# Per-slot layer-norm tail of the expert phase: variance-plus-epsilon step, target index copy, and the order of the last normalisations

A Trainium2 kernel in raw Bass, reviewed for correctness before it was run.

## The reference

~~~python
import numpy as np
import jax
import jax.numpy as jnp
def _softmax(x, axis=-1):
    return jax.nn.softmax(x, axis=axis)
def _gelu(x):
    return jax.nn.gelu(x, approximate=True)
def _silu(x):
    return jax.nn.silu(x)
def _sigmoid(x):
    return jax.nn.sigmoid(x)
def _layernorm(x, axis=-1, eps=1e-05):
    m = jnp.mean(x, axis=axis, keepdims=True)
    v = jnp.var(x, axis=axis, keepdims=True)
    return (x - m) / jnp.sqrt(v + eps)
def _scatter_add(tgt, idx, src, axis=0):
    return tgt.at[idx].add(src)
def _segment_sum(src, seg, n):
    return jax.ops.segment_sum(src, seg, n)
kernel_name = 'mk_seq_postln_d1_jaxref_r4_1a34f2'
def setup_inputs(seed: int=0):
    np.random.seed(seed)
    _w = jnp.asarray
    def _L0_attn_setup():
        import jax, jax.numpy as jnp
        import numpy as np
        B, S, D, H = (2, 512, 256, 16)
        DK = D // H
        THETA = 10000.0
        def _rope_tables(seq_len, d_k, theta):
            pos = jnp.arange(seq_len, dtype=jnp.float32)
            dim = jnp.arange(0, d_k, 2, dtype=jnp.float32)
            inv_freq = 1.0 / theta ** (dim / d_k)
            angle = pos[:, None] * inv_freq[None, :]
            angle = jnp.repeat(angle, 2, axis=-1)
            return (jnp.cos(angle), jnp.sin(angle))
        def _apply_rope(x, cos, sin):
            x1 = x[..., ::2]
            x2 = x[..., 1::2]
            x_perm = jnp.stack([-x2, x1], axis=-1).reshape(x.shape)
            return x * cos + x_perm * sin
        key = jax.random.key(seed)
        ks = jax.random.split(key, 5)
        std = np.sqrt(2.0 / (D + D)).astype(np.float32)
        return {'x': jax.random.normal(ks[0], (B, S, D), dtype=jnp.float32), 'Wq': jax.random.normal(ks[1], (D, D), dtype=jnp.float32) * std, 'Wk': jax.random.normal(ks[2], (D, D), dtype=jnp.float32) * std, 'Wv': jax.random.normal(ks[3], (D, D), dtype=jnp.float32) * std, 'Wo': jax.random.normal(ks[4], (D, D), dtype=jnp.float32) * std}
    _L0_attn_in = _L0_attn_setup()
    def _L0_ffn_setup():
        import jax, jax.numpy as jnp
        import numpy as np
        H = 256
        I = 512
        E = 8
        B, S = (2, 1024)
        EPS = 1e-05
        INIT = 0.02
        def _layernorm(x, w, b):
            mu = jnp.mean(x, axis=-1, keepdims=True)
            var = jnp.mean(jnp.square(x - mu), axis=-1, keepdims=True)
            return (x - mu) * jax.lax.rsqrt(var + EPS) * w + b
        key = jax.random.key(seed)
        ks = jax.random.split(key, 9)
        return {'hidden_states': jax.random.normal(ks[0], (B, S, H), jnp.float32), 'ln_w': jnp.ones((H,), jnp.float32), 'ln_b': jnp.zeros((H,), jnp.float32), 'router_w': jax.random.normal(ks[1], (H, E), jnp.float32) * INIT, 'gate_w': jax.random.normal(ks[2], (E, H, I), jnp.float32) * INIT, 'up_w': jax.random.normal(ks[3], (E, H, I), jnp.float32) * INIT, 'down_w': jax.random.normal(ks[4], (E, I, H), jnp.float32) * INIT, 'sh_gate': jax.random.normal(ks[5], (H, I), jnp.float32) * INIT, 'sh_up': jax.random.normal(ks[6], (H, I), jnp.float32) * INIT, 'sh_down': jax.random.normal(ks[7], (I, H), jnp.float32) * INIT}
    _L0_ffn_in = _L0_ffn_setup()
    _d = {'L0_attn_x': _L0_attn_in['x'], 'L0_attn_Wq': _L0_attn_in['Wq'], 'L0_attn_Wk': _L0_attn_in['Wk'], 'L0_attn_Wv': _L0_attn_in['Wv'], 'L0_attn_Wo': _L0_attn_in['Wo'], 'L0_ffn_ln_w': _L0_ffn_in['ln_w'], 'L0_ffn_ln_b': _L0_ffn_in['ln_b'], 'L0_ffn_router_w': _L0_ffn_in['router_w'], 'L0_ffn_gate_w': _L0_ffn_in['gate_w'], 'L0_ffn_up_w': _L0_ffn_in['up_w'], 'L0_ffn_down_w': _L0_ffn_in['down_w'], 'L0_ffn_sh_gate': _L0_ffn_in['sh_gate'], 'L0_ffn_sh_up': _L0_ffn_in['sh_up'], 'L0_ffn_sh_down': _L0_ffn_in['sh_down']}
    _x0 = _d['L0_attn_x']
    _d['L0_attn_x'] = jax.random.normal(jax.random.fold_in(jax.random.key(seed), 1), (4, 1024, 256), dtype=_x0.dtype)
    del _x0
    return _d
def reference(L0_attn_x, L0_attn_Wq, L0_attn_Wk, L0_attn_Wv, L0_attn_Wo, L0_ffn_ln_w, L0_ffn_ln_b, L0_ffn_router_w, L0_ffn_gate_w, L0_ffn_up_w, L0_ffn_down_w, L0_ffn_sh_gate, L0_ffn_sh_up, L0_ffn_sh_down):
    def _L0_attn_ref(x, Wq, Wk, Wv, Wo):
        import jax, jax.numpy as jnp
        import numpy as np
        B, S, D, H = (2, 512, 256, 16)
        DK = D // H
        THETA = 10000.0
        def _rope_tables(seq_len, d_k, theta):
            pos = jnp.arange(seq_len, dtype=jnp.float32)
            dim = jnp.arange(0, d_k, 2, dtype=jnp.float32)
            inv_freq = 1.0 / theta ** (dim / d_k)
            angle = pos[:, None] * inv_freq[None, :]
            angle = jnp.repeat(angle, 2, axis=-1)
            return (jnp.cos(angle), jnp.sin(angle))
        def _apply_rope(x, cos, sin):
            x1 = x[..., ::2]
            x2 = x[..., 1::2]
            x_perm = jnp.stack([-x2, x1], axis=-1).reshape(x.shape)
            return x * cos + x_perm * sin
        seq_len = x.shape[-2]
        def split_heads(t):
            return t.reshape(*t.shape[:-1], H, DK).swapaxes(-3, -2)
        Q = split_heads(jnp.einsum('bsd,od->bso', x, Wq))
        K = split_heads(jnp.einsum('bsd,od->bso', x, Wk))
        V = split_heads(jnp.einsum('bsd,od->bso', x, Wv))
        cos, sin = _rope_tables(seq_len, DK, THETA)
        Q = _apply_rope(Q, cos, sin)
        K = _apply_rope(K, cos, sin)
        scale = 1.0 / np.sqrt(DK).astype(np.float32)
        logits = jnp.einsum('bhnd,bhmd->bhnm', Q, K) * scale
        causal = jnp.tril(jnp.ones((seq_len, seq_len), dtype=bool))
        logits = jnp.where(causal, logits, -jnp.inf)
        probs = jax.nn.softmax(logits, axis=-1)
        attn = jnp.einsum('bhnm,bhmd->bhnd', probs, V)
        attn = attn.swapaxes(-3, -2).reshape(*x.shape[:-1], D)
        return jnp.einsum('bsd,od->bso', attn, Wo)
    def _L0_ffn_ref(hidden_states, ln_w, ln_b, router_w, gate_w, up_w, down_w, sh_gate, sh_up, sh_down):
        import jax, jax.numpy as jnp
        import numpy as np
        H = 256
        I = 512
        E = 8
        B, S = (2, 1024)
        EPS = 1e-05
        INIT = 0.02
        def _layernorm(x, w, b):
            mu = jnp.mean(x, axis=-1, keepdims=True)
            var = jnp.mean(jnp.square(x - mu), axis=-1, keepdims=True)
            return (x - mu) * jax.lax.rsqrt(var + EPS) * w + b
        b, s, h = hidden_states.shape
        normed = _layernorm(hidden_states, ln_w, ln_b)
        xf = normed.reshape(-1, h)
        logits = xf @ router_w
        top_idx = jnp.argmax(logits, axis=-1)
        top_score = jax.nn.sigmoid(jnp.max(logits, axis=-1))
        def body(acc, ew):
            g, u, d, e = ew
            w = jnp.where(top_idx == e, top_score, 0.0)[:, None]
            xe = xf * w
            hmid = jax.nn.silu(xe @ g) * (xe @ u)
            return (acc + hmid @ d, None)
        routed, _ = jax.lax.scan(body, jnp.zeros_like(xf), (gate_w, up_w, down_w, jnp.arange(E)))
        shared = jax.nn.silu(xf @ sh_gate) * (xf @ sh_up) @ sh_down
        moe_out = (routed + shared).reshape(b, s, h)
        return hidden_states + moe_out
    x = L0_attn_x
    x = _layernorm(x + _L0_attn_ref(x, L0_attn_Wq, L0_attn_Wk, L0_attn_Wv, L0_attn_Wo), axis=-1)
    x = _layernorm(x + _L0_ffn_ref(x, L0_ffn_ln_w, L0_ffn_ln_b, L0_ffn_router_w, L0_ffn_gate_w, L0_ffn_up_w, L0_ffn_down_w, L0_ffn_sh_gate, L0_ffn_sh_up, L0_ffn_sh_down), axis=-1)
    return x
_drawn_inputs = setup_inputs
def setup_inputs(seed=0):
    import zlib
    import numpy as np
    out = dict(_drawn_inputs(seed))
    spreads = {'L0_ffn_ln_w': (1.0, 0.6), 'L0_ffn_ln_b': (0.0, 0.8)}
    factors = {'L0_ffn_router_w': 8.0,
     'L0_ffn_gate_w': 8.0,
     'L0_ffn_up_w': 8.0,
     'L0_ffn_down_w': 8.0,
     'L0_ffn_sh_gate': 4.632,
     'L0_ffn_sh_up': 4.541,
     'L0_ffn_sh_down': 4.569}
    for name, (base, spread) in spreads.items():
        noise = np.random.default_rng([zlib.crc32(name.encode()), seed]).standard_normal(out[name].shape)
        drawn = base * np.exp(spread * noise) if base else spread * noise
        out[name] = jnp.asarray(drawn.astype(out[name].dtype))
    for name, factor in factors.items():
        out[name] = (out[name] * factor).astype(out[name].dtype)
    return out
~~~

## The kernel before

This version passed the check below.

Parts that the change does not touch are left out, as marked.

~~~python
from contextlib import ExitStack
import itertools
import concourse.bass as bass
from concourse import mybir
import numpy as np
F32 = mybir.dt.float32
BF16 = mybir.dt.bfloat16
I32 = mybir.dt.int32
ALU = mybir.AluOpType
ACT = mybir.ActivationFunctionType
X = mybir.AxisListType.X
P = 128
BATCH, SEQ, D = 4, 1024, 256
HEADS = 16
DK = D // HEADS
TOKENS = BATCH * SEQ
DC = D // P
BLOCK = 512
BT = BLOCK // P
BLOCKS = TOKENS // BLOCK
TILES = TOKENS // P
SEQ_TILES = SEQ // P
GROUP = 4
GROUPS = HEADS // GROUP
UNITS = BATCH * GROUPS
GD = GROUP * DK
THETA = 10000.0
EPS = 1e-5
NEG = -3.0e38
PARTS = 3
K_PART = [0, 0, 1, 1, 0, 2]
Q_PART = [0, 1, 0, 1, 2, 0]
ROWS = DK * len(K_PART)
ROWS_MAX = ROWS + PARTS
EXPERTS = 8
INNER = 512
IC = INNER // P
REGION = TOKENS + P
HALF = P // 2
SPLITS = 5
FULLS = 31
LISTED = FULLS + SPLITS - 1
SLOTS = FULLS + SPLITS
SPLIT_FROM = 16
RECORD = D + 16
SQUARE = 32
def wait(eng, semaphore, value):
    if not isinstance(value, int) or value > 0:
        eng.wait_ge(semaphore, value)
def stand(eng, marker):
    eng.sem_inc(marker, 1)
class Bufs:
    def __init__(self, nc, ctx):
        self.nc, self.ctx = nc, ctx
    def sb(self, name, shape, dtype=F32):
        return self.ctx.enter_context(self.nc.sbuf_tensor(name, shape, dtype))
    def ps(self, name, shape, dtype=F32):
        return self.ctx.enter_context(self.nc.psum_tensor(name, shape, dtype))
    def sem(self, name):
        return self.ctx.enter_context(self.nc.semaphore(name))
class Unit:
    RING = 3
# ... lines 63 to 74 left out
OWN_STEPS = 8
# ... lines 76 to 111 left out
class Maxima:
    BANKS = 3
    def __init__(self, nc, early, b, scratch, ident):
# ... lines 115 to 137 left out
        self.normed = b.sem("normed")
        self.pool_stood, self.dve_stood = b.sem("pool_stood_a"), b.sem("dve_stood_a")
        self.max_ps = None
    def bank(self, kind, u, n):
# ... lines 142 to 202 left out
    def reduce(self, dve, u, which):
# ... lines 204 to 206 left out
        for n in which:
# ... lines 208 to 211 left out
            if chunk == t // BT and heads == 1:
                wait(dve, self.piece_reduced, self.PIECES * u.i + n - 3)
                stand(dve, self.dve_stood)
                nc.vector.tensor_tensor_reduce(
                    self.masked_out[:, n % 6, :keys], self.bank("piece", u.i, n)[:, :keys],
# ... lines 217 to 228 left out
    def split_neg(self, pool, u):
# ... lines 230 to 234 left out
        wait(pool, self.neg_loaded, 16 * PARTS * u.i)
        stand(pool, self.pool_stood)
        nc.gpsimd.tensor_copy(neg_parts[:, 0], neg_max[:]).then_inc(self.neg_split, 1)
        pool.wait_ge(self.neg_split, n + 1)
        nc.gpsimd.tensor_tensor(neg_rest[:], neg_max[:], neg_parts[:, 0], ALU.subtract).then_inc(self.neg_split, 1)
        pool.wait_ge(self.neg_split, n + 2)
        stand(pool, self.pool_stood)
        nc.gpsimd.tensor_copy(neg_parts[:, 1], neg_rest[:]).then_inc(self.neg_split, 1)
        pool.wait_ge(self.neg_split, n + 3)
# ... lines 244 to 258 left out
def project(nc, io, keep, scratch):
    v_all, m, qk_ps = keep["v_all"], keep["maxima"], keep["qk_ps"]
    first, second = Unit.number(0), Unit.number(1)
    PAIRS = 2 * BLOCKS
    RING = 4
    LATE = 8
# ... lines 265 to 268 left out
    with ExitStack() as ctx:
# ... lines 270 to 294 left out
        stored = [b.sem(f"stored{r}") for r in range(RING)]
        dve_stood, pool_stood = b.sem("dve_stood"), b.sem("pool_stood")
        x_cols = io["x_cols"].rearrange("(c p) t -> p c t", p=P)
        block = ctx.enter_context(nc.Block(no_gpsimd_drain=True))
# ... lines 299 to 493 left out
class Front:
    RANKS = P
    QUAD = 32
    VEC_STEPS = 17
    CONSTS = 15
    def __init__(self, nc, io, keep, scratch, b):
# ... lines 500 to 525 left out
        self.rstd = b.sb("rstd", [P, BT])
        self.minus_half = b.sb("minus_half", [P, BT])
        self.top = b.sb("top", [P, BT])
        self.score = b.sb("score", [P, 2, BT])
# ... lines 530 to 566 left out
        self.row_tails_set, self.sum_tails_set = b.sem("row_tails_set"), b.sem("sum_tails_set")
        self.dve_stood, self.pool_stood = b.sem("dve_stood"), b.sem("pool_stood")
        self.front_ps = self.route_ps = None
    def turn_out(self, dve, u, c):
# ... lines 571 to 575 left out
        self.nc.vector.transpose(self.out_t[:], self.out_sb[:]).then_inc(self.out_turned, 1)
    def normalise(self, dve, u, c):
        if u.i < 0:
            return
# ... lines 580 to 671 left out
    def take_moments(self, dve, i, source):
# ... lines 673 to 675 left out
        self.link(dve, i, last)
        stand(dve, self.dve_stood)
        for t in range(BT):
            last = nc.vector.bn_aggr(self.moments[:, t], self.stats[:, t])
# ... lines 680 to 755 left out
    def make_rstd(self, pool, i, which):
        nc = self.nc
        k = 2 * i + which
        pool.wait_ge(self.moments_made, k + 1)
        stand(pool, self.pool_stood)
        nc.gpsimd.tensor_scalar(self.var_eps[:], self.moments[:, :, 1], EPS, None, ALU.add).then_inc(self.pool_step, 1)
        pool.wait_ge(self.pool_step, k + 1)
        nc.gpsimd.tensor_tensor(self.rstd[:], self.var_eps[:], self.minus_half[:], ALU.pow).then_inc(self.rstd_made, 1)
    def make_consts(self, pool):
        nc = self.nc
        nc.gpsimd.memset(self.minus_half[:], -0.5).then_inc(self.const_step, 1)
        nc.gpsimd.memset(self.ones[:], 1.0).then_inc(self.const_step, 1)
        nc.gpsimd.memset(self.before[:], 1.0).then_inc(self.const_step, 1)
# ... lines 769 to 784 left out
    def fill_tails(self, sp):
        sp.wait_ge(self.const_step, self.CONSTS)
        for e in range(EXPERTS):
            first = slice(e * REGION, e * REGION + P)
            sp.dma_start(self.scratch["rows"][first], self.tail_row[:, :D]).then_inc(self.row_tails_set, 16)
            sp.dma_start(self.scratch["sums"][first], self.tail_row[:]).then_inc(self.sum_tails_set, 16)
    def start_vector(self, dve):
        nc = self.nc
# ... lines 793 to 809 left out
def attend(nc, io, keep, scratch):
    ident, v_all, m, f = keep["ident"], keep["v_all"], keep["maxima"], keep["front"]
    heads_stored, out_copied, out_turned = f.heads_stored, f.out_copied, f.out_turned
    OPEN = {"turn_heads": (UNITS - 2, 8), "times_wo": (UNITS - 2, 9), "norm": (UNITS - 1, 0), "scale": (UNITS - 1, 3),
            "turn_xf": (UNITS - 1, 7), "route": (UNITS - 1, 9)}
    RING = Unit.RING
    steps, places = m.steps, m.places
    STEPS = len(steps)
    DIAGONAL = [s for s, (c, mt, _) in enumerate(steps) if mt >= BT * c]
    k_stack, q_stack, normed = m.k_stack, m.q_stack, m.normed
    with ExitStack() as ctx:
# ... lines 821 to 827 left out
        pv_done = b.sem("pv_done")
        pool_stood = m.pool_stood
        f.front_ps, f.route_ps = m.max_ps[:, :DC], m.max_ps[:, 0]
        block = ctx.enter_context(nc.Block(no_gpsimd_drain=True))
# ... lines 832 to 941 left out
        def _(dve):
            def step(u):
                for s in range(STEPS):
                    if s == 2:
                        f.turn_out(dve, u.ahead(-1), 1)
                    if s == 4:
                        f.normalise(dve, u.ahead(-1), 1)
                    if s == 6:
                        f.turn_out(dve, u, 0)
                    if s == 7:
                        f.normalise(dve, u, 0)
                    if s == OWN_STEPS:
                        m.combine(dve, u.ahead(1))
# ... lines 955 to 974 left out
        def _(pool):
            for r in range(RING):
                nc.gpsimd.memset(v_ones[:, r], 1.0).then_inc(v_filled, 1)
            def group_v(u):
# ... lines 979 to 981 left out
                pool.wait_ge(v_filled, min(u.i + 1, RING))
                stand(pool, pool_stood)
                nc.gpsimd.tensor_copy(v_ones[:, u.slot, :, :, :DK],
                                      v_all[:, u.i].rearrange("p t (h d) -> p t h d", h=GROUP)).then_inc(v_grouped, 1)
            def drop_later_keys(u, s):
                c, mt, n0 = steps[s]
                pool.wait_ge(exp_done, 2 * (STEPS * u.i + s) + 2)
                stand(pool, pool_stood)
                tile = probs[:, s % RING, :, n0:n0 + P]
                nc.gpsimd.affine_select(out=tile, in_=tile, compare_op=ALU.is_ge, fill=0.0, base=0,
# ... lines 992 to 994 left out
                    if s in DIAGONAL:
                        drop_later_keys(u, s)
                    if s == 8:
                        group_v(u.ahead(1))
                    if s == 9:
                        m.split_neg(pool, u.ahead(1))
                        if u.i == 0:
                            pool.wait_ge(m.neg_split, 4 * 2)
                            f.make_consts(pool)
                    if (u.i, s) == OPEN["norm"]:
                        f.make_rstd(pool, 0, 0)
                    if (u.i, s) == OPEN["scale"]:
                        f.make_rstd(pool, 0, 1)
            group_v(Unit.number(0))
            each_unit(step)
def by_batch(eng, step):
    step(0)
    with eng.Fori(1, BATCH - 1) as batch:
        step(batch)
    step(BATCH - 1)
def feed(nc, io, keep, scratch, out):
    ident, wo_t, gate_w, up_w, down_w = keep["ident"], keep["wo_t"], keep["gate"], keep["up"], keep["down"]
    f = keep["front"]
    ROW_RING, SUM_RING = 4, 3
    sh_gate, sh_up, x1, xf_t, place_i = f.sh_gate, f.sh_up, f.x1, f.xf_t, f.place_i
    token, rstd, minus_half, counts = f.token, f.rstd, f.minus_half, f.counts
    region_i, slot_i, ones_e = f.region_i, f.slot_i, f.ones_e
    row_tails_set, sum_tails_set = f.row_tails_set, f.sum_tails_set
    ffn_in, up_done, added = f.ffn_in, f.up_done, f.added
    dve_stood, pool_stood = f.dve_stood, f.pool_stood
    xf_made, xf_t_kept, placed = f.xf_made, f.xf_t_kept, f.placed
    row_made, token_used = f.row_made, f.token_used
    rows_scattered, sums_scattered, row = f.rows_scattered, f.sums_scattered, f.row
    with ExitStack() as ctx:
        b = Bufs(nc, ctx)
        sh_down = b.sb("sh_down_sb", [P, IC, D])
        total = b.sb("total", [P, 2, BT, RECORD])
        silu = b.sb("silu", [P, 2, INNER])
        hidden_t = b.sb("hidden_t", [P, 2, INNER])
        shared_t = b.sb("shared_t", [P, IC, BLOCK])
        region = b.sb("region", [P, EXPERTS])
        last_base = b.sb("last_base", [P, EXPERTS])
        from_start = b.sb("from_start", [P, EXPERTS])
        ceil_i = b.sb("ceil_i", [P, EXPERTS], I32)
        tiles = b.sb("tiles", [P, EXPERTS])
        ends = b.sb("ends", [P, EXPERTS])
        starts = b.sb("starts", [P, EXPERTS])
        slot = b.sb("slot", [P, LISTED])
        begun = b.sb("begun", [P, LISTED, EXPERTS])
        owner = b.sb("owner", [P, LISTED])
        base = b.sb("base", [P, LISTED])
        bases = b.sb("bases", [P, LISTED, EXPERTS])
        owner_i = b.sb("owner_i", [P, LISTED], I32)
        source_i = b.sb("source_i", [P, LISTED], I32)
        odd_ends = b.sb("odd_ends", [P, EXPERTS])
        extra = b.sb("extra", [P, 1])
        half = b.sb("half", [P, 2 * SPLITS])
        half_base = b.sb("half_base", [P, 2 * SPLITS])
        half_owner = b.sb("half_owner", [P, 2 * SPLITS])
        is_extra = b.sb("is_extra", [P, 2 * SPLITS])
        of_extra = b.sb("of_extra", [P, SPLITS - 1, 2])
        half_source_i = b.sb("half_source_i", [P, 2 * SPLITS], I32)
        half_owner_i = b.sb("half_owner_i", [P, 2 * SPLITS], I32)
        rows = b.sb("rows_in", [P, ROW_RING, D])
        sums = b.sb("sums_in", [P, SUM_RING, RECORD])
        rows_t = f.out_sb[:].rearrange("p (o d) -> p o d", o=2)
        target_i = b.sb("target_i", [P, 2], I32)
        final = f.out_t[:].rearrange("p (o d) -> p o d", o=2)
        slot_stats = b.sb("slot_stats", [P, 6])
        slot_moments = b.sb("slot_moments", [P, 2, 2])
        slot_var = b.sb("slot_var", [P, 1])
        slot_rstd = b.sb("slot_rstd", [P, 2])
        front_ps = b.ps("front_ps", [P, DC, BLOCK])
        gate_ps = b.ps("gate_ps", [P, 2, INNER])
        up_ps = b.ps("up_ps", [P, 2, INNER])
        hidden_ps = b.ps("hidden_ps", [P, INNER])
        down_ps = b.ps("down_ps", [P, D])
        table_step, tables_made, sources_made = b.sem("table_step"), b.sem("tables_made"), b.sem("sources_made")
        halves_made = b.sem("halves_made")
        split_turned, split_kept = b.sem("split_turned"), b.sem("split_kept")
        down_copied = [b.sem("down_copied0"), b.sem("down_copied1")]
        down_now = f.x1
        rows_in = [b.sem(f"rows_in{r}") for r in range(ROW_RING)]
        sums_in = [b.sem(f"sums_in{r}") for r in range(SUM_RING)]
        rows_turned, total_zeroed = b.sem("rows_turned"), b.sem("total_zeroed")
        targets_made, slot_stats_made, slot_moments_made = (
            b.sem("targets_made"), b.sem("slot_stats_made"), b.sem("slot_moments_made"))
        slot_var_made, slot_rstd_made, final_made = (
            b.sem("slot_var_made"), b.sem("slot_rstd_made"), b.sem("final_made"))
        out_stored = [b.sem("out_stored0"), b.sem("out_stored1")]
        gate_done, silu_made, hidden_made = b.sem("gate_done"), b.sem("silu_made"), b.sem("hidden_made")
        down_done = b.sem("down_done")
        down_in = b.sem("sh_down_in")
        f.front_ps, f.route_ps = front_ps, hidden_ps
        block = ctx.enter_context(nc.Block(no_gpsimd_drain=True))
        gate_copied, up_copied, act_stood = b.sem("gate_copied"), b.sem("up_copied"), b.sem("act_stood")
        gate_now = f.heads
        up_now = f.res[:].rearrange("p o t d -> p o (t d)").rearrange("p o (c n) -> p o c n", c=DC)
        def block_down(i, t):
            second = t == 1 or (t == BT - 1 and isinstance(i, int) and i == BLOCKS - 1)
            return hidden_ps[:, D:] if second else down_ps[:]
        def is_split(j):
            return SPLIT_FROM <= j < SPLIT_FROM + SPLITS
        def full_of(j):
            return j if j < SPLIT_FROM else j - SPLITS
        def slot_of(w):
            return w if w < SPLIT_FROM else w + SPLITS
        def copies(j):
            return sum(2 if is_split(k) else 1 for k in range(j + 1))
        def weights_free(eng, done, j):
            if is_split(j) or is_split(j - 1) or is_split(j - 2):
                eng.wait_ge(done, TILES + j)
            elif j >= 2:
                eng.wait_ge(done, TILES + j - 1)
        def rows_loads(j):
            return sum(P // SQUARE * (2 if is_split(k) else 1) for k in range(j % ROW_RING, j + 1, ROW_RING))
        def sums_loads(j):
            return sum(2 if is_split(k) else 1 for k in range(j % SUM_RING, j + 1, SUM_RING))
        def slot_down(j):
            return front_ps[:, 1, :D] if j % 2 else down_ps[:]
        @block.sync
        def _(sp):
            sp.dma_start(sh_down[:], io["sh_down"].rearrange("(c p) n -> p c n", p=P)).then_inc(down_in, 16)
            sp.wait_ge(f.heads_stored[0], 16 * GROUP * (UNITS - 1))
            sp.wait_ge(f.heads_stored[1], 16 * GROUP * (UNITS - 1))
            def step(batch):
                if not (isinstance(batch, int) and batch == 0):
                    f.load(sp, 2 * batch + 1, batch, 1)
                if not (isinstance(batch, int) and batch == BATCH - 1):
                    f.load(sp, 2 * batch + 2, batch + 1, 0)
                if isinstance(batch, int) and batch == 0:
                    f.store_heads(sp, Unit.number(UNITS - 1), 1)
                    sp.wait_ge(f.heads_stored[0], 16 * GROUP * UNITS)
                    sp.wait_ge(f.heads_stored[1], 16 * GROUP * UNITS)
            by_batch(sp, step)
            def load_rows(j):
                if j >= SLOTS:
                    return
                if j >= ROW_RING:
                    sp.wait_ge(rows_turned, j - ROW_RING + 1)
                if is_split(j):
# ... lines 1136 to 1151 left out
            def load_sums(j):
                if j >= SLOTS:
                    return
                if j >= SUM_RING:
                    sp.wait_ge(added, TILES + j - SUM_RING + 1)
                    sp.wait_ge(targets_made, j - SUM_RING + 1)
                if is_split(j):
                    for h in range(2):
                        k = 2 * (j - SPLIT_FROM) + h
                        start = sp.value_load(half_source_i[0:1, k:k + 1], min_val=0, max_val=EXPERTS * REGION - P)
                        sp.dma_start(sums[h * HALF:(h + 1) * HALF, j % SUM_RING],
                                     scratch["sums"][bass.ds(start, HALF)]).then_inc(sums_in[j % SUM_RING], 16)
                    return
                w = full_of(j)
                start = sp.value_load(source_i[0:1, w:w + 1], min_val=0, max_val=EXPERTS * REGION - P)
                sp.dma_start(sums[:, j % SUM_RING], scratch["sums"][bass.ds(start, P)]).then_inc(
                    sums_in[j % SUM_RING], 16)
            sp.wait_ge(sources_made, 1)
            for odd in range(2):
# ... lines 1171 to 1175 left out
            for j in range(2):
                load_sums(j)
            for j in range(SLOTS):
                if j + ROW_RING == SPLIT_FROM:
                    sp.wait_ge(halves_made, 1)
# ... lines 1181 to 1183 left out
        def _(pe):
# ... lines 1185 to 1229 left out
            def expert_gate(j):
                if j >= SLOTS:
                    return
                pe.wait_ge(rows_turned, j + 1)
# ... lines 1234 to 1246 left out
            def expert_up(j):
                if j >= SLOTS:
                    return
                pe.wait_ge(hidden_made, TILES + j - 1)
# ... lines 1251 to 1321 left out
            by_batch(pe, step)
            for j in range(SLOTS):
                expert_gate(j + 1)
                turn_split(j)
# ... lines 1326 to 1328 left out
        def _(act):
# ... lines 1330 to 1333 left out
            def copy_gate(j):
                if j >= SLOTS:
                    return
                weights_free(act, gate_done, j)
                if is_split(j):
                    act.wait_ge(halves_made, 1)
                    for h in range(2):
                        k = 2 * (j - SPLIT_FROM) + h
                        e = act.value_load(half_owner_i[0:1, k:k + 1], min_val=0, max_val=EXPERTS - 1)
                        stand(act, act_stood)
                        nc.scalar.copy(gate_now[:, h], gate_w[:, e]).then_inc(gate_copied, 1)
                    return
                w = full_of(j)
                e = act.value_load(owner_i[0:1, w:w + 1], min_val=0, max_val=EXPERTS - 1)
                stand(act, act_stood)
                nc.scalar.copy(gate_now[:, w % 2], gate_w[:, e]).then_inc(gate_copied, 1)
            def keep_split(j):
# ... lines 1351 to 1354 left out
            def copy_down(j):
# ... lines 1356 to 1360 left out
                if j > SPLIT_FROM:
                    act.wait_ge(down_done, TILES + j)
                stand(act, act_stood)
                nc.scalar.copy(down_now[:, 0], down_w[:, e]).then_inc(down_copied[0], 1)
            def load_weights(e):
# ... lines 1366 to 1398 left out
            by_batch(act, step)
            for j in range(SLOTS):
                if j + 1 < SLOTS:
                    copy_down(j)
                    make_silu(BLOCKS, j + 1)
# ... lines 1404 to 1406 left out
        def _(dve):
# ... lines 1408 to 1425 left out
            def turn_rows(j):
                if j >= SLOTS:
                    return
                dve.wait_ge(rows_in[j % ROW_RING], 16 * rows_loads(j))
# ... lines 1430 to 1432 left out
            def copy_up(j):
                if j >= SLOTS:
                    return
                weights_free(dve, up_done, j)
                if is_split(j):
                    for h in range(2):
                        k = 2 * (j - SPLIT_FROM) + h
                        e = dve.value_load(half_owner_i[0:1, k:k + 1], min_val=0, max_val=EXPERTS - 1)
                        stand(dve, dve_stood)
                        nc.vector.tensor_copy(up_now[:, h], up_w[:, e]).then_inc(up_copied, 1)
                    return
                w = full_of(j)
                e = dve.value_load(owner_i[0:1, w:w + 1], min_val=0, max_val=EXPERTS - 1)
                stand(dve, dve_stood)
                nc.vector.tensor_copy(up_now[:, w % 2], up_w[:, e]).then_inc(up_copied, 1)
            count = [0]
# ... lines 1449 to 1482 left out
            def copy_down(j):
# ... lines 1484 to 1487 left out
                if j > SPLIT_FROM:
                    dve.wait_ge(down_done, TILES + j)
                stand(dve, dve_stood)
                nc.vector.tensor_copy(down_now[:, 1], down_w[:, e]).then_inc(down_copied[1], 1)
            def make_halves(part):
# ... lines 1493 to 1513 left out
                    chain(nc.vector.tensor_scalar(half[:], half[:], extra[:], None, ALU.min))
                if part == 4:
                    chain(nc.vector.tensor_tensor(begun[:, :2 * SPLITS], odd_starts[:].unsqueeze(1).to_broadcast(wide),
                                                  half[:].unsqueeze(2).to_broadcast(wide), ALU.is_le))
                    chain(nc.vector.tensor_tensor(bases[:, :2 * SPLITS], begun[:, :2 * SPLITS],
                                                  half_last[:].unsqueeze(1).to_broadcast(wide), ALU.mult))
                    chain(nc.vector.tensor_reduce(half_base[:], bases[:, :2 * SPLITS], X, ALU.max))
                    chain(nc.vector.tensor_reduce(half_owner[:], begun[:, :2 * SPLITS], X, ALU.add))
                if part == 5:
                    chain(nc.vector.tensor_scalar(half_owner[:], half_owner[:], -1.0, 0.0, ALU.add, ALU.max))
                    chain(nc.vector.tensor_copy(of_extra[:, :, 0], base[:, FULLS:]))
                    chain(nc.vector.tensor_scalar(of_extra[:, :, 1], base[:, FULLS:], float(HALF), None, ALU.add))
                    marked = is_extra[:, :2 * SPLITS - 2].rearrange("p (s h) -> p s h", h=2)
                    chain(nc.vector.tensor_tensor(of_extra[:], of_extra[:], marked, ALU.mult))
                if part == 6:
                    pairs = of_extra[:].rearrange("p s h -> p (s h)")
                    chain(nc.vector.tensor_tensor(half_base[:, :2 * SPLITS - 2], half_base[:, :2 * SPLITS - 2], pairs, ALU.add))
                    marked = is_extra[:, :2 * SPLITS - 2].rearrange("p (s h) -> p s h", h=2)
                    chain(nc.vector.tensor_tensor(of_extra[:], marked, owner[:, FULLS:].unsqueeze(2).to_broadcast(
                        [P, SPLITS - 1, 2]), ALU.mult))
                    chain(nc.vector.tensor_tensor(half_owner[:, :2 * SPLITS - 2], half_owner[:, :2 * SPLITS - 2], pairs, ALU.add))
                if part == 7:
                    chain(nc.vector.tensor_copy(half_source_i[:], half_base[:]))
                    nc.vector.tensor_copy(half_owner_i[:], half_owner[:]).then_inc(halves_made, 1)
                    dve.wait_ge(halves_made, 1)
            def block_step(i, odd, batch, nxt, after):
                def front(part):
                    if nxt is not None:
                        part(dve, i + 1, nxt, 1 - odd)
                front(f.add_heads)
                if nxt is not None:
                    times_up(i, 0)
                front(f.norm_first)
                if nxt is not None:
                    times_up(i, 1)
                front(f.scale_second)
                times_up(i, 2)
                times_up(i, 3)
                front(f.shift_second)
                add_shared(i, 0, odd, batch)
                if nxt is None:
                    turn_rows(0)
                add_shared(i, 1, odd, batch)
                if after is not None:
                    f.turn_heads(dve, i + 2, after, odd)
                add_shared(i, 2, odd, batch)
                front(f.choose)
                front(f.make_score)
                add_shared(i, 3, odd, batch)
                if nxt is None:
                    turn_rows(1)
                    times_up(BLOCKS, 0)
                    copy_up(1)
                front(f.find_place)
            def step(batch):
                last = isinstance(batch, int) and batch == BATCH - 1
                block_step(2 * batch, 0, batch, batch, None if last else batch + 1)
                if last:
                    make_tables()
                    dve.wait_ge(tables_made, 1)
                    dve.wait_ge(keep["weights_in"], 16 * 2 * EXPERTS)
                    copy_up(0)
                block_step(2 * batch + 1, 1, batch, *[None if last else batch + 1] * 2)
            def add_sum(j):
                dve.wait_ge(down_done, TILES + j + 1)
                dve.wait_ge(sums_in[j % SUM_RING], 16 * sums_loads(j))
                if j >= 2:
                    dve.wait_ge(out_stored[j % 2], 16 * (j // 2))
                nc.vector.tensor_tensor(final[:, j % 2], slot_down(j), sums[:, j % SUM_RING, :D],
                                        ALU.add).then_inc(added, 1)
                nc.vector.tensor_copy(target_i[:, j % 2:j % 2 + 1],
                                      sums[:, j % SUM_RING, D:D + 1]).then_inc(targets_made, 1)
                dve.wait_ge(added, TILES + j + 1)
                if j >= 1:
                    dve.wait_ge(slot_moments_made, j)
                nc.vector.bn_stats(slot_stats[:], final[:, j % 2]).then_inc(slot_stats_made, 1)
                dve.wait_ge(slot_stats_made, j + 1)
                stand(dve, dve_stood)
                nc.vector.bn_aggr(slot_moments[:, j % 2], slot_stats[:]).then_inc(slot_moments_made, 1)
            def normalise(j):
                dve.wait_ge(slot_rstd_made, j + 1)
                dve.wait_ge(slot_moments_made, j + 1)
                nc.vector.tensor_scalar(final[:, j % 2], final[:, j % 2], slot_moments[:, j % 2, 0:1],
                                        slot_rstd[:, j % 2:j % 2 + 1], ALU.subtract, ALU.mult).then_inc(final_made, 1)
            dve.wait_ge(total_zeroed, 1)
            f.make_score(dve, 0, 0, 0)
            f.turn_heads(dve, 1, 0, 1)
            f.turn_out(dve, Unit.number(UNITS - 1), 1)
            f.normalise(dve, Unit.number(UNITS - 1), 1)
            by_batch(dve, step)
            for j in range(SLOTS):
                turn_rows(j + 2)
                if j + 1 < SLOTS:
                    times_up(BLOCKS, j + 1)
                if j >= 1:
                    normalise(j - 1)
                copy_up(j + 2)
                copy_down(j + 1)
                add_sum(j)
                make_halves(j - 2)
            normalise(SLOTS - 1)
        @block.gpsimd
        def _(pool):
            def scatter_rows(i, odd):
                pool.wait_ge(placed, i + 1)
                pool.wait_ge(row_made, i + 1)
                stand(pool, pool_stood)
                for t in range(BT):
                    nc.gpsimd.indirect_dma_start(
                        scratch["rows"], bass.IndirectOffsetOnAxis(place_i[:, odd, t:t + 1], 0),
                        row[:, odd, t], None).then_inc(rows_scattered[odd], 16)
            def scatter_sums(i, odd, tiles=range(BT)):
                pool.wait_ge(token_used, i + 1)
                for t in tiles:
                    pool.wait_ge(added, BT * i + t + 1)
                    stand(pool, pool_stood)
                    nc.gpsimd.indirect_dma_start(
                        scratch["sums"], bass.IndirectOffsetOnAxis(place_i[:, odd, t:t + 1], 0),
                        total[:, odd, t], None).then_inc(sums_scattered[odd], 16)
            def front(i, odd):
                f.make_rstd(pool, i, 0)
                f.make_rstd(pool, i, 1)
                if not isinstance(i, int) or i >= 2:
                    scatter_sums(i - 2, odd)
                if isinstance(i, int) and i == BLOCKS - 1:
                    scatter_sums(i - 1, 1 - odd, range(BT - 1))
                scatter_rows(i, odd)
            def step(batch):
                front(2 * batch + 1, 1)
                if not (isinstance(batch, int) and batch == BATCH - 1):
                    front(2 * batch + 2, 0)
            def make_slot_rstd(j):
                pool.wait_ge(slot_moments_made, j + 1)
                nc.gpsimd.tensor_scalar(slot_var[:], slot_moments[:, j % 2, 1:2], EPS, None,
                                        ALU.add).then_inc(slot_var_made, 1)
                if j >= 2:
                    pool.wait_ge(final_made, j - 1)
                pool.wait_ge(slot_var_made, j + 1)
                nc.gpsimd.tensor_tensor(slot_rstd[:, j % 2:j % 2 + 1], slot_var[:], minus_half[:, 0:1],
                                        ALU.pow).then_inc(slot_rstd_made, 1)
            def scatter_out(j):
                pool.wait_ge(final_made, j + 1)
                pool.wait_ge(targets_made, j + 1)
                if j >= 1:
                    pool.wait_ge(out_stored[(j - 1) % 2], 16 * ((j - 1) // 2 + 1))
                nc.gpsimd.indirect_dma_start(
                    out, bass.IndirectOffsetOnAxis(target_i[:, j % 2:j % 2 + 1], 0),
                    final[:, j % 2], None).then_inc(out_stored[j % 2], 16)
            nc.gpsimd.memset(total[:, :, :, D:], 0.0).then_inc(total_zeroed, 1)
            pool.wait_ge(row_tails_set, 16 * EXPERTS)
            pool.wait_ge(sum_tails_set, 16 * EXPERTS)
            scatter_rows(0, 0)
            by_batch(pool, step)
            scatter_sums(BLOCKS - 2, 0, range(BT - 1, BT))
            scatter_sums(BLOCKS - 1, 1)
            for j in range(SLOTS):
                if j >= 1:
                    scatter_out(j - 1)
                make_slot_rstd(j)
            scatter_out(SLOTS - 1)
            pool.wait_ge(out_stored[0], 16 * ((SLOTS + 1) // 2))
            pool.wait_ge(out_stored[1], 16 * (SLOTS // 2))
def layer(nc, io, out):
    scratch = {
        "qk": [nc.dram_tensor(f"{n}_parts", [UNITS, PARTS, GD, SEQ], BF16).ap() for n in "qk"],
        "heads": nc.dram_tensor("heads_rows", [UNITS, 2, BLOCK, GD], F32).ap(),
        "rows": nc.dram_tensor("expert_rows", [EXPERTS * REGION, D], F32).ap(),
        "sums": nc.dram_tensor("expert_sums", [EXPERTS * REGION, RECORD], F32).ap(),
    }
    with ExitStack() as ctx:
        b = Bufs(nc, ctx)
        keep = {
            "ident": b.sb("ident", [P, P]),
            "wo_t": b.sb("wo_t", [P, DC, D]),
            "weights_in": b.sem("weights_in"),
            "down_in": b.sem("down_in"),
        }
        with ExitStack() as early_ctx:
            early = Bufs(nc, early_ctx)
            keep["maxima"] = Maxima(nc, early, b, scratch, keep["ident"])
            keep["qk_ps"] = early.ps("qk_ps", [P, 2, 2, BLOCK])
        keep["gate"] = b.sb("gate_sb", [P, EXPERTS, DC, INNER])
        keep["up"] = b.sb("up_sb", [P, EXPERTS, DC, INNER])
        shared = b.sb("v_then_down", [P, TOKENS * D // P])
        keep["v_all"] = shared[:].rearrange("p (u t e) -> p u t e", u=UNITS, t=SEQ_TILES)
        keep["down"] = shared[:].rearrange("p (e c d) -> p e c d", e=EXPERTS, c=IC)
        with ExitStack() as banks_ctx:
            keep["maxima"].max_ps = Bufs(nc, banks_ctx).ps("max_ps", [P, Maxima.BANKS, BLOCK])
            project(nc, io, keep, scratch)
            keep["front"] = Front(nc, io, keep, scratch, b)
            attend(nc, io, keep, scratch)
        feed(nc, io, keep, scratch, out)
_INPUTS = {
    "x": "L0_attn_x", "Wq": "L0_attn_Wq", "Wk": "L0_attn_Wk", "Wv": "L0_attn_Wv", "Wo": "L0_attn_Wo",
    "ln_w": "L0_ffn_ln_w", "ln_b": "L0_ffn_ln_b", "router_w": "L0_ffn_router_w", "gate_w": "L0_ffn_gate_w",
    "up_w": "L0_ffn_up_w", "down_w": "L0_ffn_down_w", "sh_gate": "L0_ffn_sh_gate", "sh_up": "L0_ffn_sh_up",
    "sh_down": "L0_ffn_sh_down",
}
def kernel(**inputs):
    from concourse import bacc
    from concourse.bass_utils import run_bass_kernel_spmd
    arrays = {name: np.ascontiguousarray(inputs[given]) for name, given in _INPUTS.items()}
    shape = arrays["x"].shape
    arrays["x"] = arrays["x"].reshape(TOKENS, D)
    order = rope_order()
    arrays["x_cols"] = np.ascontiguousarray(arrays["x"].T)
    arrays["Wq"] = np.ascontiguousarray(arrays["Wq"][order].T)
    arrays["Wk"] = np.ascontiguousarray(arrays["Wk"][order].T)
    arrays["Wv"] = np.ascontiguousarray(arrays["Wv"].T)
# ... lines 1723 to 1725 left out
    io = {name: nc.dram_tensor(f"in_{name}", a.shape, mybir.dt.from_np(a.dtype), kind="ExternalInput").ap()
          for name, a in arrays.items()}
    out = nc.dram_tensor("out", [TOKENS + P, D], F32, kind="ExternalOutput").ap()
# ... lines 1729 to 1732 left out
~~~

## The change

In the expert phase each slot's rows are summed, normalised and scattered to the output. The change moves the variance-plus-epsilon add from GpSimd to VectorE, straight after `bn_aggr`, so that GpSimd only has the power to compute. It gives `slot_var` one column per slot parity and delays the copy of the target index until after the statistics that the critical path needs. In the last trips, the call that normalises slot `SLOTS - 2` moves to the end of trip 34, still before the last slot's sum.

~~~diff
--- before.py
+++ after.py
@@ -1061,9 +1061,9 @@
         target_i = b.sb("target_i", [P, 2], I32)
         final = f.out_t[:].rearrange("p (o d) -> p o d", o=2)
         slot_stats = b.sb("slot_stats", [P, 6])
         slot_moments = b.sb("slot_moments", [P, 2, 2])
-        slot_var = b.sb("slot_var", [P, 1])
+        slot_var = b.sb("slot_var", [P, 2])
         slot_rstd = b.sb("slot_rstd", [P, 2])
         front_ps = b.ps("front_ps", [P, DC, BLOCK])
         gate_ps = b.ps("gate_ps", [P, 2, INNER])
         up_ps = b.ps("up_ps", [P, 2, INNER])
@@ -1580,17 +1580,20 @@
                 if j >= 2:
                     dve.wait_ge(out_stored[j % 2], 16 * (j // 2))
                 nc.vector.tensor_tensor(final[:, j % 2], slot_down(j), sums[:, j % SUM_RING, :D],
                                         ALU.add).then_inc(added, 1)
-                nc.vector.tensor_copy(target_i[:, j % 2:j % 2 + 1],
-                                      sums[:, j % SUM_RING, D:D + 1]).then_inc(targets_made, 1)
                 dve.wait_ge(added, TILES + j + 1)
                 if j >= 1:
                     dve.wait_ge(slot_moments_made, j)
                 nc.vector.bn_stats(slot_stats[:], final[:, j % 2]).then_inc(slot_stats_made, 1)
                 dve.wait_ge(slot_stats_made, j + 1)
                 stand(dve, dve_stood)
                 nc.vector.bn_aggr(slot_moments[:, j % 2], slot_stats[:]).then_inc(slot_moments_made, 1)
+                dve.wait_ge(slot_moments_made, j + 1)
+                nc.vector.tensor_scalar(slot_var[:, j % 2:j % 2 + 1], slot_moments[:, j % 2, 1:2], EPS, None,
+                                        ALU.add).then_inc(slot_var_made, 1)
+                nc.vector.tensor_copy(target_i[:, j % 2:j % 2 + 1],
+                                      sums[:, j % SUM_RING, D:D + 1]).then_inc(targets_made, 1)
             def normalise(j):
                 dve.wait_ge(slot_rstd_made, j + 1)
                 dve.wait_ge(slot_moments_made, j + 1)
                 nc.vector.tensor_scalar(final[:, j % 2], final[:, j % 2], slot_moments[:, j % 2, 0:1],
@@ -1604,14 +1607,16 @@
             for j in range(SLOTS):
                 turn_rows(j + 2)
                 if j + 1 < SLOTS:
                     times_up(BLOCKS, j + 1)
-                if j >= 1:
+                if 1 <= j < SLOTS - 1:
                     normalise(j - 1)
                 copy_up(j + 2)
                 copy_down(j + 1)
                 add_sum(j)
                 make_halves(j - 2)
+                if j == SLOTS - 2:
+                    normalise(j)
             normalise(SLOTS - 1)
         @block.gpsimd
         def _(pool):
             def scatter_rows(i, odd):
@@ -1642,15 +1647,13 @@
                 front(2 * batch + 1, 1)
                 if not (isinstance(batch, int) and batch == BATCH - 1):
                     front(2 * batch + 2, 0)
             def make_slot_rstd(j):
-                pool.wait_ge(slot_moments_made, j + 1)
-                nc.gpsimd.tensor_scalar(slot_var[:], slot_moments[:, j % 2, 1:2], EPS, None,
-                                        ALU.add).then_inc(slot_var_made, 1)
                 if j >= 2:
                     pool.wait_ge(final_made, j - 1)
                 pool.wait_ge(slot_var_made, j + 1)
-                nc.gpsimd.tensor_tensor(slot_rstd[:, j % 2:j % 2 + 1], slot_var[:], minus_half[:, 0:1],
+                stand(pool, pool_stood)
+                nc.gpsimd.tensor_tensor(slot_rstd[:, j % 2:j % 2 + 1], slot_var[:, j % 2:j % 2 + 1], minus_half[:, 0:1],
                                         ALU.pow).then_inc(slot_rstd_made, 1)
             def scatter_out(j):
                 pool.wait_ge(final_made, j + 1)
                 pool.wait_ge(targets_made, j + 1)
~~~

## The check

The check is the build for the chip, then a run in the instruction-level simulator with its race detector on. The run must end, and the outputs must be finite and agree with the reference within bounds. The ways it can end:

A. it passes
B. a data race: two accesses to the same memory (SBUF, PSUM or DRAM) that nothing orders, a PSUM bank conflict among them
C. a semaphore race: a wait that different increments can meet, or an increment or clear that is not ordered with a wait and can change what the wait sees
D. deadlock or hang: instructions wait on each other for ever, whether the build finds the cycle, the simulator stops, or the run times out
E. NaN or inf turns up in an output or on the way
F. wrong values: finite, but they differ from the reference by more than the check allows
G. a read of memory that was never written or still holds another tile's data, or an access out of bounds
H. the build refuses the kernel: no space, an operand or instruction that the hardware rules do not allow, or a check of the builder such as low-precision accumulation
I. the chip stops the program with an error

## The review, before the run

Numbers used: SLOTS = 36, so the last trips are j = 34 and j = 35.

**Normalise order and count (riskiest).** The loop now calls `normalise(j - 1)` for j = 1..34, which covers slots 0..33. The new tail `if j == SLOTS - 2: normalise(j)` covers slot 34, and the final call covers slot 35. That makes 36 calls in ascending order, so `final_made` still means "slots 0..n-1 done".

**Deadlock at the tail.**
- DVE's `normalise(34)` needs `slot_rstd_made` >= 35, from Pool trip 34.
- That trip first runs `scatter_out(33)`, which needs `final_made` >= 34. `normalise(33)` supplies it earlier in DVE trip 34.
- It also needs `targets_made` >= 34, from `add_sum(33)`, and `out_stored[0]` >= 16*17, from slots 0, 2, ..., 32.
- `make_slot_rstd(34)` needs `final_made` >= 33 and `slot_var_made` >= 35. The latter comes from `add_sum(34)`, which precedes `normalise(34)` on DVE.
- `add_sum(35)` waits for `out_stored[1]` >= 16*17. The 17th odd scatter is slot 33, already issued.
- `times_up(BLOCKS, 35)` and `copy_down(35)` are called in trip 34 before the new wait, so PE is not starved. No cycle.

**Steady state.** DVE trip j waits for `slot_rstd_made` >= j. Pool trip j-1 supplies it, needing from DVE nothing later than `normalise(j-2)` and `add_sum(j-1)`, both from DVE trip j-1, and otherwise the completion of a scatter that Pool issued in an earlier trip. Closed.

**`slot_var`.**
- DVE writes column j%2 after `dve.wait_ge(slot_moments_made, j + 1)`. Pool reads it after `pool.wait_ge(slot_var_made, j + 1)`.
- The column is reused at j+2. Before `add_sum(j+2)`, DVE has passed `normalise(j+1)`, which waited for `slot_rstd_made` >= j+2, so Pool's read for slot j is finished. For j+2 = 35 the moved `normalise(34)` gives the same guarantee.

**`slot_moments`.** Pool no longer reads it. The new DVE read for slot j-2 is ordered before `bn_aggr` for j through `slot_var_made` and `slot_rstd_made`. The scalar read in `normalise(j-2)` is ordered through `final_made`, `scatter_out(j-2)`, `make_slot_rstd(j-1)` and `slot_rstd_made`. Both chains hold at j = 35.

**`slot_rstd`.** Pool overwrites column j%2 only after `pool.wait_ge(final_made, j - 1)`, so `normalise(j-2)` has read it. Unchanged.

**`final`.** `normalise(34)` directly follows `add_sum(34)`. The sum, `bn_stats` and `bn_aggr` have each been waited for by then. Reuse by `add_sum(35)` is guarded by `out_stored[1]`.

**`target_i` and `sums`.** The copy moves to the end of `add_sum`. It still follows the `out_stored[j % 2]` wait that frees `target_i` and the `sums_in` wait that fills its source. `load_sums` still waits for both `added` and `targets_made`, and `scatter_out` still waits for `targets_made`. Later increments only delay SP; nothing left in `add_sum(j)` depends on the load being delayed.

**Semaphores.** `slot_var_made` now has one incrementing engine, DVE, with 36 increments, and one waiter, Pool, with thresholds 1..36. `stand(pool, pool_stood)` adds 36 increments to a counter that the shown code never waits on. Two waits followed by a stand already appear in `scatter_rows`.

**Operands and numerics.** All slices are [P, 1], fp32 except for the int32 `target_i`, on 4-byte boundaries and start at partition 0. There is no PSUM operand on Pool. EPS remains an fp32 immediate, and the `pow` against `minus_half` is the same instruction on a different column. Every `slot_var` column is written before it is read.

**Space.** `slot_var` grows by 4 bytes per partition. SBUF is visibly reused here (`final` in `out_t`, `up_now` in `res`), so a full allocation is conceivable but very unlikely at this size.

**Least trusted place.** The tail trips 34 and 35, where the old one-slot lag is broken; traced above with numbers, they hold.

Chances: A 93%, B 2%, C 1%, D 1.5%, E 0.3%, F 0.7%, G 0.3%, H 1%, I 0.2%.

Forecast: A.

## The result

The version passed the check. It also gave the right result on a Trainium2 chip.

## An earlier try

An earlier version of this change failed with a data race:

~~~text
RaceCondition: Single-core race (core 0)
WRITE(out) without proper synchronization with prior op WRITE(out) that updates out_stored0 to 16, but this WRITE only waited on out_stored0 >= 0. Both are SDMA packets (numbered per (queue, engine) ring, over the whole run, in the order their producers registered them): prior is packet #64 on SWDGE queue 0 (qPoolDynamic) engine 15; current is packet #65 on SWDGE queue 0 (qPoolDynamic) engine 0: different SDMA engines of one queue, and nothing but a waited semaphore orders packets across engines. Remedy: wait the earlier DMA's semaphore before issuing the later one, or keep every packet of one [cut]
Prior Instruction I-17683 :  PL DMACopy out=[dt.float32@out_set:[[256, 4224], [1, 256]]] in=[dt.float32@out_t_set:[[512, 128], [1, 256]], dt.int32@target_i_set:[[2, 128], [1, 1]], R[Pool_last_index_17681]] queue=qPoolDynamic mode=Copy oob_is_err=True cce_op=AluOpType.bypass single_packet=False ant_dge_precooked=False  update:S[out_stored0]+=16
[cut]
~~~

From that version to this one:

~~~diff
--- before.py
+++ after.py
@@ -1651,18 +1651,20 @@
                 if j >= 2:
                     pool.wait_ge(final_made, j - 1)
                 pool.wait_ge(slot_var_made, j + 1)
                 stand(pool, pool_stood)
                 nc.gpsimd.tensor_tensor(slot_rstd[:, j % 2:j % 2 + 1], slot_var[:, j % 2:j % 2 + 1], minus_half[:, 0:1],
                                         ALU.pow).then_inc(slot_rstd_made, 1)
             def scatter_out(j):
                 pool.wait_ge(final_made, j + 1)
                 pool.wait_ge(targets_made, j + 1)
+                if j >= 1:
+                    pool.wait_ge(out_stored[(j - 1) % 2], 16 * ((j - 1) // 2 + 1))
                 nc.gpsimd.indirect_dma_start(
                     out, bass.IndirectOffsetOnAxis(target_i[:, j % 2:j % 2 + 1], 0),
                     final[:, j % 2], None).then_inc(out_stored[j % 2], 16)
             nc.gpsimd.memset(total[:, :, :, D:], 0.0).then_inc(total_zeroed, 1)
             pool.wait_ge(row_tails_set, 16 * EXPERTS)
             pool.wait_ge(sum_tails_set, 16 * EXPERTS)
             scatter_rows(0, 0)
             by_batch(pool, step)
             scatter_sums(BLOCKS - 2, 0, range(BT - 1, BT))
~~~

## Which parts matter

Each of these was run through the same check:

- the change without its part at lines 1584 to 1585 (from `nc.vector.tensor_copy(target_i[:, j % 2:j % 2 + 1],`) of the kernel before: failed with a data race ("RaceCondition: Single-core race (core 0) / WRITE(sums_in) without proper synchronization with prior op READ(sums_in) which is DVE instruction #1522, but this WRITE is only synchronized with DVE instructions through #1518. The current op is SDMA packets on HWDGE queue of SP (qSPDynamicHW) engines 0,1,2,3,4,5,6,7,8,9,10,11,12,13,14,15 (#570 on engine 0). / Prior Instruction I-15732 : DVE TensorCopy out=[dt.int32@target_i_set:[[2, 128], [1, 1]]] in=[dt.float32@sums_in_set+256:[[816, 128], [1, 1]]]  update:S[targets_made]++1")
- the change without its part at lines 1593 to 1593 (from `def normalise(j):`) of the kernel before: deadlocked ("DeadlockException: Deadlock detected! / simulate(): machine quiescent with 37 timeline(s) still parked — deadlock: /   core 0 I-11806: parked on DeviceAcquire { device: Engine { engine: PE, component: WAIT_STAGE }, role: OTHER, parts: DeviceParts { mask: 65535, mode: 0 } }")
- the change without its part at lines 1646 to 1652 (from `pool.wait_ge(slot_moments_made, j + 1)`) of the kernel before: was refused by the build ("AssertionError: tensor_scalar free size mismatch: AP[0] has 2 elements per partition, AP[1] has 1 elements per partition /   line 1710, in layer: feed(nc, io, keep, scratch, out) /   line 1620, in feed: @block.gpsimd")

## Why

The result rests on three handovers and one output order. SLOTS is 36.

**`target_i` and the `sums` ring.** The copy into `target_i` is now the last instruction of `add_sum`. SP reloads a ring place only after `sp.wait_ge(added, TILES + j - SUM_RING + 1)` and `sp.wait_ge(targets_made, j - SUM_RING + 1)`, so both readers of that place have finished. This needs exactly one `targets_made` increment per slot.

The run that kept the old copy as well raised two per slot. For `load_sums(3)` the threshold is 1, and the early copy meets it while the late copy has still to read the place. The tool reports this: the write into `sums_in` is ordered only through DVE #1518, against a read by #1522. Its read offset of 256, with 816 elements per row, is the target column of ring place 0.

**`slot_var`.** DVE writes it and Pool reads it after `pool.wait_ge(slot_var_made, j + 1)`. DVE raises the counter 36 times, and Pool waits for 1 to 36.

The run without the new DVE lines leaves no increment of `slot_var_made` or `targets_made`. Pool's first call in its slot loop is `make_slot_rstd(0)`, which waits for `slot_var_made` >= 1. In code order DVE then reaches `normalise(0)` in trip 1 and waits there for Pool, while `load_sums(3)` waits on `targets_made`. The printed message names a parked PE instruction, and PE is downstream of these.

The run with the old `make_slot_rstd` was refused. `slot_var[:]` now has two elements per partition and the source has one. That refusal hides a second fault: two engines would have raised `slot_var_made` (not run).

Inside `add_sum`, `dve.wait_ge(slot_moments_made, j + 1)` stands between `bn_aggr` and the add that reads its result. The VectorE page of the Trainium skill says that back-to-back instructions on this engine do not make such a read safe. Leaving out the wait was not run.

**The tail.** Calls to `normalise` cover slots 0 to 33 in trips 1 to 34, slot 34 at the end of trip 34, and slot 35 after the loop. `normalise(34)` waits for `make_slot_rstd(34)` on Pool. Before that call Pool runs `scatter_out(33)`, which needs `final_made` >= 34, and `normalise(33)` has raised it earlier in DVE's trip 34.

`add_sum(35)` waits for `out_stored[1]` at 16*17, which is the 17 odd slots up to 33. Keeping the old condition `j >= 1` would have normalised slot 34 twice and pushed `final_made` ahead of the slots (not run).

**Writes to `out`.** `pool.wait_ge(out_stored[(j - 1) % 2], 16 * ((j - 1) // 2 + 1))` makes every scatter wait for the one before it. The earlier try lacked this line and failed with a write against a write on `out`.

The prior write raised `out_stored0` to 16, so it was slot 0's scatter. The current one must be slot 1's, because slot 2's sum already waits for `out_stored[0]` at 16. The waits in `add_sum` protect `final` and `target_i` per parity, and they do not order neighbouring scatters.

**Not settled.** No run leaves out the reordered `normalise` calls alone or keeps a one-column `slot_var`. By the code, one column may have been enough, since `normalise(j)` precedes `add_sum(j + 1)` in every trip. What `stand(pool, pool_stood)` contributes is not shown either.

## On a chip

This version also gave the right result on a Trainium2 chip, so its values do not rest on the simulator alone. A correct run does not prove every ordering. The DMA page of the Trainium skill says nothing orders DMAs across the 16 engines, so the order of successive scatters rests on the `out_stored` wait in the code; whether two of them name the same row of `out` is not shown. Whether the change saves time is not shown.

## The review in hindsight

The forecast of A was right. The deciding step was the count at the tail: 36 `normalise` calls in ascending order, with `scatter_out(33)` and `make_slot_rstd(34)` placed in Pool's code order before concluding "No cycle."

The review also relied on one incrementing engine for `slot_var_made` and on `load_sums` waiting for both `added` and `targets_made`. The runs with a part left out show that a doubled `targets_made` increment leads to a race, and that losing the increments of `slot_var_made` and `targets_made` together leads to a deadlock.

There is one real gap. `out` never got a line as a written buffer. The review used the `out_stored` wait in `scatter_out` only as a link in the deadlock trace ("`out_stored[0]` >= 16*17"), and it treated the wait in `add_sum` as the guard of `final`. It did not say that the first wait alone orders successive scatters into `out`, which is where the earlier try failed. The line was present, so the forecast did not suffer.

## What to carry to other kernels

When an instruction that raises a semaphore is moved, check that the old copy is gone and that the new one exists: here a doubled increment raced, and two counters left without increments deadlocked. Count increments per slot against every waiter, including the engine that reloads the source.
Treat a DRAM output as a buffer with its own write-after-write order. Waits that free the SBUF source per parity do not order neighbouring scatters into the same tensor.
When a scratch tile is widened, check every operand that still takes the whole tile.
